# A change to a kernel

A Trainium2 kernel in raw Bass. Each change is traced through the code before it is run; then its result is given, and at the end why.

## The inputs

From the reference program:

~~~python
kernel_name = 'mk_adj_resnorm_d2_adj_r2_f175dc'
_drawn_inputs = setup_inputs
def setup_inputs(seed: int=0):
    np.random.seed(seed)
    _w = jnp.asarray
    def _rec_inputs():
        import jax
        import jax.numpy as jnp
        _gk = jax.random.key(seed)
        x = 7.22e-05 + 1 * jax.random.normal(jax.random.fold_in(_gk, 1), (4096, 256), jnp.float32)
        _w = (1.0 + jnp.arange(4096, dtype=jnp.float32)) ** (-0.5)
        _w = _w / _w.mean()
        _pij = jnp.clip(0.00195312 * _w[:, None] * _w[None, :], 0.0, 1.0)
        _a = jax.random.uniform(jax.random.fold_in(_gk, 2), (4096, 4096)) < _pij
        _a = jnp.logical_or(_a, jnp.eye(4096, dtype=bool))
        _af = _a.astype(jnp.float32)
        _af = _af * jax.random.uniform(jax.random.fold_in(_gk, 3), (4096, 4096), jnp.float32, 0.05, 1)
        adj = _af
        return (x, adj)
    x, adj = _rec_inputs()
    def _L0_gnn_setup():
        import jax, jax.numpy as jnp
        import numpy as np
        N, NFEAT, NHID = (8192, 256, 256)
        def _gc_layer(x, adj, W):
            support = adj @ x
            h = jnp.concatenate([x, support], axis=1)
            return h @ W
        key = jax.random.key(seed)
        k1, k2, k3, k4 = jax.random.split(key, 4)
        x = jax.random.normal(k1, (N, NFEAT), dtype=jnp.float32)
        adj = jax.random.uniform(k2, (N, N), dtype=jnp.float32)
        stdv1 = 1.0 / np.sqrt(NHID)
        W1 = jax.random.uniform(k3, (2 * NFEAT, NHID), dtype=jnp.float32, minval=-stdv1, maxval=stdv1)
        W2 = jax.random.uniform(k4, (2 * NHID, NHID), dtype=jnp.float32, minval=-stdv1, maxval=stdv1)
        return {'x': x, 'adj': adj, 'W1': W1, 'W2': W2}
    _L0_gnn_all = _L0_gnn_setup()
    _L0_gnn_in = {k: v for k, v in _L0_gnn_all.items() if k in ('W1', 'W2')}
    del _L0_gnn_all
    def _L1_gnn_setup():
        import jax, jax.numpy as jnp
        import numpy as np
        N = 4096
        D_IN = 256
        D_OUT = 256
        EDGE_P = 0.004
        def _xavier_uniform(key, fan_in, fan_out):
            bound = np.sqrt(6.0 / (fan_in + fan_out))
            return jax.random.uniform(key, (fan_in, fan_out), jnp.float32, -bound, bound)
        key = jax.random.key(seed)
        kx, ks, kw, ku = jax.random.split(key, 4)
        x = jax.random.normal(kx, (N, D_IN), dtype=jnp.float32)
        S = (jax.random.uniform(ks, (N, N), dtype=jnp.float32) < EDGE_P).astype(jnp.float32)
        W = _xavier_uniform(kw, D_IN, D_OUT)
        U = _xavier_uniform(ku, D_OUT, D_OUT)
        return {'x': x, 'S': S, 'W': W, 'U': U}
    _L1_gnn_all = _L1_gnn_setup()
    _L1_gnn_in = {k: v for k, v in _L1_gnn_all.items() if k in ('W', 'U')}
    del _L1_gnn_all
    return {'x': x, 'adj': adj, 'L0_gnn_W1': _L0_gnn_in['W1'], 'L0_gnn_W2': _L0_gnn_in['W2'], 'L1_gnn_W': _L1_gnn_in['W'], 'L1_gnn_U': _L1_gnn_in['U']}
def setup_inputs(seed=0):
    import zlib
    import numpy as np
    out = dict(_drawn_inputs(seed))
    spreads = {}
    factors = {}
    for name, (base, spread) in spreads.items():
        noise = np.random.default_rng([zlib.crc32(name.encode()), seed]).standard_normal(out[name].shape)
        drawn = base * np.exp(spread * noise) if base else spread * noise
        out[name] = jnp.asarray(drawn.astype(out[name].dtype))
    for name, factor in factors.items():
        out[name] = (out[name] * factor).astype(out[name].dtype)
    return out
~~~

## The kernel

This version passes the check below. Parts that the changes do not touch are left out, as marked.

~~~python
from contextlib import ExitStack
import concourse.bass as bass
from concourse import mybir
F32 = mybir.dt.float32
F32R = mybir.dt.float32r
BF16 = mybir.dt.bfloat16
ALU = mybir.AluOpType
ACT = mybir.ActivationFunctionType
AX = mybir.AxisListType
ds = bass.ds
P = 128
N = 4096
D = 256
FT = D // P
ROWS = 512
NB = N // ROWS
NT = N // P
TPB = ROWS // P
STEPS = 16
RAW = 4
CH = 512
NC = N // CH
HI, LO = 0, 1
EPS = 1e-5
BIG = 1e30
def is_static(v):
    return isinstance(v, int)
def convolution(nc, layer, keep, adjT, src_dram, x_rows, hT_dram, x1_dram):
# ... lines 29 to 31 left out
    W, WA, ident = keep["W"][layer], keep["WA"], keep["ident"]
    with ExitStack() as ctx:
        def sb(name, shape, dt):
            return ctx.enter_context(nc.sbuf_tensor(f"{name}{layer}", shape, dt))
        def ps(name):
            return ctx.enter_context(nc.psum_tensor(f"{name}{layer}", [P, 512], F32))
        def sem(name):
            return ctx.enter_context(nc.semaphore(f"{name}{layer}"))
        raw = sb("adj_raw", [P, RAW, 2 * ROWS], F32)
        adj = sb("adj_parts", [P, 2, 2, 2, ROWS], F32R)
# ... lines 42 to 52 left out
        proj_done, turn_done = sem("proj_done"), sem("turn_done")
# ... lines 54 to 64 left out
            y_ready, stats_ready, mv_ready = sem("y_ready"), sem("stats_ready"), sem("mv_ready")
            veps_ready, rstd_ready, x1_ready = sem("veps_ready"), sem("rstd_ready"), sem("x1_ready")
            x1T_hi, x1T_lo, att_done = sem("x1T_hi"), sem("x1T_lo"), sem("att_done")
        LAG = 1 if first else 2
        def walk(eng, step):
            for b in range(2):
                for j in range(STEPS):
                    step(b, j)
            with eng.Fori(2, NB) as b:
                for j in range(STEPS):
                    step(b, j)
            for b in range(NB, NB + LAG):
                for j in range(STEPS):
                    step(b, j)
        def live(b):
            return not is_static(b) or 0 <= b < NB
# ... lines 81 to 83 left out
            def step(b, j):
                e = b - 1
                if live(b):
                    g = STEPS * b + j
                    if not is_static(b) or g >= RAW:
                        sp.wait_ge(adj_lo, g - RAW + 1)
                    sp.dma_start(raw[:, j % RAW, :], adjT[ds(g, 1), :, :].rearrange("o p n -> (o p) n"))\
                        .then_inc(raw_in[j % RAW], 16)
                if not live(e):
                    return
                if j == 0:
                    if not is_static(e) or e >= 1:
                        sp.wait_ge(src_lo, e)
                    sp.dma_start(src_raw[:, :, :].rearrange("p f n -> p (f n)"),
                                 src_dram[ds(e, 1), :, :].rearrange("o p n -> (o p) n")).then_inc(src_in, 16)
                if not first and j in (1, 3, 5, 7):
                    k = j // 2
                    n = TPB * e + k
                    if not is_static(e) or n >= 2:
                        sp.wait_ge(y_ready, n - 1)
                    sp.dma_start(xn[:, k % 2, :], x_rows[ds(n, 1), :, :].rearrange("o p n -> (o p) n"))\
                        .then_inc(x_in[k % 2], 16)
            walk(sp, step)
        @block.gpsimd
        def _(pool):
            if first:
                return
            with pool.Fori(0, NB) as e:
                for k in range(TPB):
                    n = TPB * e + k
                    pool.wait_ge(veps_ready, n + 1)
                    nc.gpsimd.tensor_tensor(rstd[:, k % 2, :], veps[:, k % 2, :], keep["neg_half"][:, :],
                                            ALU.pow).then_inc(rstd_ready, 1)
        @block.scalar
        def _(act):
            def step(b, j):
# ... lines 120 to 151 left out
                if first:
# ... lines 153 to 163 left out
                    if j == 12:
                        for r in range(2):
                            act.wait_ge(turn_done, 2 * e + r + 1)
                            nc.scalar.activation(made[:, ds(TPB * e + 2 * r, 2), HI, :],
                                                 turnP[r][:, :].rearrange("p (t n) -> p t n", t=2),
                                                 ACT.Copy).then_inc(made_hi, 1)
                else:
                    if j in (7, 9, 11, 13):
# ... lines 172 to 176 left out
                    if j == 14:
                        act.wait_ge(turn_done, TPB * e + TPB)
                        if not is_static(e) or e >= 1:
                            act.wait_ge(outT_out, 16 * e)
                            act.wait_ge(x1T_lo, e)
                        for f in range(FT):
                            nc.scalar.activation(outT[:, f, :], turnP[f][:, :], ACT.Copy).then_inc(outT_ready, 1)
                        act.wait_ge(outT_ready, 2 * e + 2)
                        act.wait_ge(proj_done, TPB * e + TPB)
                        nc.scalar.activation(src[:, :, HI, :], outT[:, :, :], ACT.Copy).then_inc(x1T_hi, 1)
                        act.dma_start(hT_dram[ds(e, 1), :, :].rearrange("o p n -> (o p) n"),
                                      outT[:, :, :].rearrange("p f n -> p (f n)")).then_inc(outT_out, 16)
            walk(act, step)
            act.wait_ge(outT_out, 16 * NB)
            if not first:
                for s in range(2):
                    act.wait_ge(x1_out[s], 16 * NT // 2)
        @block.vector
        def _(dve):
            def low(out, value, high):
                return nc.vector.tensor_tensor(out, value, high, ALU.subtract)
            def step(b, j):
                e = b - 1
                if live(b):
                    g = STEPS * b + j
                    dve.wait_ge(adj_hi, g + 1)
                    low(adj[:, j % 2, LO, :, :], raw[:, j % RAW, :].rearrange("p (t n) -> p t n", t=2),
                        adj[:, j % 2, HI, :, :].bitcast(F32)).then_inc(adj_lo, 1)
                if not first and j == 2 and live(b - 2):
                    w = b - 2
                    for r in range(2):
                        dve.wait_ge(made_hi, 2 * w + r + 1)
                        low(made[:, ds(TPB * w + 2 * r, 2), LO, :],
                            projP[r][:, :].rearrange("p (t n) -> p t n", t=2),
                            made[:, ds(TPB * w + 2 * r, 2), HI, :].bitcast(F32)).then_inc(made_lo, 1)
                if not live(e):
                    return
                if j == 0:
                    for f in range(FT):
                        dve.wait_ge(agg_hi, 2 * e + f + 1)
                        low(agg[:, f, LO, :], aggP[f][:, :], agg[:, f, HI, :].bitcast(F32)).then_inc(agg_lo, 1)
                if j == 3:
                    dve.wait_ge(src_hi, e + 1)
                    low(src[:, :, LO, :], src_raw[:, :, :], src[:, :, HI, :].bitcast(F32)).then_inc(src_lo, 1)
                if first:
                    if j == 12:
                        for r in range(2):
                            dve.wait_ge(made_hi, 2 * e + r + 1)
                            low(made[:, ds(TPB * e + 2 * r, 2), LO, :],
                                turnP[r][:, :].rearrange("p (t n) -> p t n", t=2),
                                made[:, ds(TPB * e + 2 * r, 2), HI, :].bitcast(F32)).then_inc(made_lo, 1)
                    return
                if j in (5, 7, 9, 11):
                    k = (j - 5) // 2
                    n, s = TPB * e + k, k % 2
                    dve.wait_ge(proj_done, n + 1)
                    dve.wait_ge(x_in[s], 16 * (TPB // 2 * e + k // 2 + 1))
                    nc.vector.scalar_tensor_tensor(out=y[:, s, :], in0=projP[s][:, 0:D], scalar=0.0,
                                                   in1=xn[:, s, :], op0=ALU.max, op1=ALU.add).then_inc(y_ready, 1)
                    dve.wait_ge(y_ready, n + 1)
                    nc.vector.bn_stats(stats[:, s, :], y[:, s, :]).then_inc(stats_ready, 1)
                    dve.wait_ge(stats_ready, n + 1)
                    nc.vector.memset(tick[:, :], 0.0)
                    nc.vector.bn_aggr(mv[:, s, :], stats[:, s, :]).then_inc(mv_ready, 1)
                    dve.wait_ge(mv_ready, n + 1)
                    nc.vector.tensor_scalar_add(veps[:, s, :], mv[:, s, 1:2], EPS).then_inc(veps_ready, 1)
                if j in (6, 8, 10, 12):
                    k = (j - 6) // 2
                    n, s = TPB * e + k, k % 2
                    dve.wait_ge(rstd_ready, n + 1)
                    if not is_static(e) or n >= 2:
                        dve.wait_ge(x1_out[s], 16 * (TPB // 2 * e + k // 2))
                        dve.wait_ge(turn_done, n - 1)
                    nc.vector.tensor_scalar(x1[:, s, :], y[:, s, :], mv[:, s, 0:1], rstd[:, s, :],
                                            ALU.subtract, ALU.mult).then_inc(x1_ready, 1)
                if j == 15:
                    dve.wait_ge(x1T_hi, e + 1)
                    low(src[:, :, LO, :], outT[:, :, :], src[:, :, HI, :].bitcast(F32)).then_inc(x1T_lo, 1)
            walk(dve, step)
        @block.tensor
        def _(pe):
            def three(out, stat, mov, start, stop):
                nc.tensor.matmul(out, stat(HI), mov(HI), start=start, stop=False)
                nc.tensor.matmul(out, stat(HI), mov(LO), start=False, stop=False)
                return nc.tensor.matmul(out, stat(LO), mov(HI), start=False, stop=stop)
            def step(b, j):
                e = b - 1
                if live(b):
# ... lines 265 to 280 left out
                if first:
# ... lines 282 to 292 left out
                    if j == 10:
                        for r in range(2):
# ... lines 295 to 297 left out
                            for q in range(2):
                                for f in range(FT):
                                    i = 2 * r + q
                                    last = nc.tensor.transpose(turnP[r][:, q * D + f * P:q * D + (f + 1) * P],
                                                               outT[:, f, i * P:(i + 1) * P], ident[:, :])
                            last.then_inc(turn_done, 1)
                    return
                if j in (3, 5, 7, 9):
# ... lines 306 to 310 left out
                    if k >= 2:
                        pe.wait_ge(y_ready, n - 1)
                    elif not is_static(e) or e >= 1:
                        pe.wait_ge(made_lo, 2 * e - 1 + k)
# ... lines 315 to 319 left out
                if j in (6, 8, 10, 12):
# ... lines 321 to 325 left out
                    for f in range(FT):
                        last = nc.tensor.transpose(turnP[f][:, k * P:(k + 1) * P],
                                                   x1[:, k % 2, f * P:(f + 1) * P], ident[:, :])
                    last.then_inc(turn_done, 1)
                if j == 15:
                    pe.wait_ge(x1T_lo, e + 1)
                    pe.wait_ge(y_ready, TPB * e + TPB)
                    for r in range(2):
                        for q in range(2):
# ... lines 335 to 341 left out
def setup(nc, keep, x_nodes, w1, w2, wa, waT, uT, m_dram):
    with ExitStack() as ctx:
        def sb(name, shape, dt):
            return ctx.enter_context(nc.sbuf_tensor(name, shape, dt))
        def sem(name):
            return ctx.enter_context(nc.semaphore(name))
        XS = 4
        NX = NT // XS
# ... lines 350 to 354 left out
        zP = ctx.enter_context(nc.psum_tensor("zP", [P, FT, D], F32))
        mP = ctx.enter_context(nc.psum_tensor("mP", [P, FT, D], F32))
# ... lines 357 to 363 left out
        @block.sync
        def _(sp):
            for i in range(NX):
                sp.dma_start(x_raw[:, i, :, :], x_nodes[:, i * XS:(i + 1) * XS, :]).then_inc(x_in[i], 16)
        @block.gpsimd
        def _(pool):
            nc.gpsimd.memset(keep["ident"][:, :], 0.0).then_inc(zeroed, 1)
            nc.gpsimd.memset(keep["neg_half"][:, :], -0.5).then_inc(done, 1)
            pool.wait_ge(zeroed, 1)
            nc.gpsimd.affine_select(out=keep["ident"][:, :], in_=keep["ident"][:, :], compare_op=ALU.not_equal,
                                    fill=1.0, base=0, pattern=[[-1, P]], channel_multiplier=1).then_inc(done, 1)
        @block.scalar
        def _(act):
# ... lines 377 to 382 left out
            nc.scalar.activation(W1[:, :, HI, :], w_raw[:, 0:2, :, :].rearrange("p a f n -> p (a f) n"),
                                 ACT.Copy).then_inc(w_hi, 1)
            nc.scalar.activation(W2[:, :, HI, :], w_raw[:, 2:4, :, :].rearrange("p a f n -> p (a f) n"),
                                 ACT.Copy).then_inc(w_hi, 1)
            nc.scalar.activation(WA[:, :, HI, :], w_raw[:, 4, :, :], ACT.Copy).then_inc(w_hi, 1)
            for i in range(NX):
                act.wait_ge(x_in[i], 16)
                nc.scalar.activation(X[:, i * XS:(i + 1) * XS, HI, :], x_raw[:, i, :, :],
                                     ACT.Copy).then_inc(x_hi, 1)
            act.wait_ge(m_done, 1)
            nc.scalar.activation(m[:, :, :], mP[:, :, :], ACT.Copy).then_inc(m_ready, 1)
            act.wait_ge(m_ready, 1)
            act.dma_start(m_dram, m[:, :, :]).then_inc(m_out, 16)
            act.wait_ge(m_out, 16)
        @block.vector
        def _(dve):
            sub = ALU.subtract
            dve.wait_ge(z_done, 1)
            nc.vector.tensor_copy(z[:, :, :], zP[:, :, :]).then_inc(z_ready, 1)
            dve.wait_ge(w_hi, 3)
            for out, value in ((W1, w_raw[:, 0:2, :, :].rearrange("p a f n -> p (a f) n")),
# ... lines 404 to 426 left out
def attention(nc, keep, adj_dram, x1T_dram, x1_dram, m_dram, out):
    H, XT = keep["X"], keep["H"].rearrange("p t h n -> p (t h n)").rearrange("p (f h n) -> p f h n", f=FT, h=2)
    ident = keep["ident"]
    SLOTS = 16
    BODY = 16
    LAST = NT * NC
    with ExitStack() as ctx:
        def sb(name, shape, dt):
            return ctx.enter_context(nc.sbuf_tensor(name, shape, dt))
        def ps(name, shape=(P, 512)):
            return ctx.enter_context(nc.psum_tensor(name, list(shape), F32))
        def sem(name):
            return ctx.enter_context(nc.semaphore(name))
        adj = sb("adj", [P, SLOTS, CH], F32)
        pm = sb("pm", [P, NC, CH], F32)
        bias = sb("bias", [P, 2, CH], BF16)
        turned = sb("turned", [P, 2, 2, CH], F32R)
        M = sb("score_m", [P, FT, 2, D], F32R)
        strip = sb("strip", [P, (2 * NC - 1) * P], BF16)
        q = sb("q", [P, FT, 2, 2 * P], F32R)
        mx, sums = sb("mx", [P, 2, NC], F32), sb("sums", [P, 2, NC], F32)
        mrow, nmax = sb("mrow", [P, 2, 1], F32), sb("nmax", [P, 2, 1], F32)
        rsum, rinv = sb("rsum", [P, 2, 1], F32), sb("rinv", [P, 2, 1], F32)
        tick = sb("tick_att", [P, 1], F32)
        cross = sb("cross", [P, D], F32)
        both = sb("both", [P, D], F32)
# ... lines 453 to 457 left out
        scoreP = [ps(f"scoreP{i}") for i in range(4)]
        turnP = [ps("turn_att0"), ps("turn_att1")]
        accP = ps("accP")
        qP = ps("qP", (P, FT, 2 * P))
# ... lines 462 to 468 left out
        q_done, q_hi, q_lo = sem("q_done"), sem("q_hi"), sem("q_lo")
        diag_added, bias_ready = sem("diag_added"), sem("bias_ready")
        scores_done, masked, mrow_ready, nmax_ready = (sem(n) for n in
                                                       ("scores_done", "masked", "mrow_ready", "nmax_ready"))
        exp_done, weighted, turn_done = sem("exp_done"), sem("weighted"), sem("turn_att_done")
        turned_hi, turned_lo, av_done = sem("turned_hi"), sem("turned_lo"), sem("av_done")
        cross_ready, acc_read, rsum_ready, rinv_ready = (sem(n) for n in
                                                         ("cross_ready", "acc_read", "rsum_ready", "rinv_ready"))
        y_ready, stats_ready, mv_ready = sem("y_att_ready"), sem("stats_att_ready"), sem("mv_att_ready")
        veps_ready, rstd_ready, fin_ready = sem("veps_att_ready"), sem("rstd_att_ready"), sem("fin_ready")
        def walk(eng, step, tail=BODY + 1):
            for s in range(BODY):
                step(0, s)
            with eng.Fori(1, NT // 2 - 1) as k:
                for s in range(BODY):
                    step(k, s)
            for s in range(BODY + tail):
                step(NT // 2 - 1 + s // BODY, s % BODY)
        def live(k, s, back):
            return not is_static(k) or 0 <= BODY * k + s - back < LAST
        block = ctx.enter_context(nc.Block())
        @block.sync
        def _(sp):
            def adj_load(k, s8):
                w = SLOTS // 2 * k + s8
                sp.dma_start(adj[:, 2 * s8:2 * s8 + 2, :].rearrange("p c n -> p (c n)"),
                             adj_dram[ds(w, 1), :, :].rearrange("o p n -> (o p) n")).then_inc(adj_in[s8], 16)
            def x1_load(n, s):
                sp.dma_start(x1[:, s, :], x1_dram[ds(n, 1), :, :].rearrange("o p n -> (o p) n"))\
                    .then_inc(x1_in[s], 16)
            def stage(c):
                r = c % 4
                sp.dma_start(adj[:, 8 + 2 * r:10 + 2 * r, :], x1T_dram[c, :, :]
                             .rearrange("p (f n) -> p f n", f=FT)).then_inc(xt_in[r], 16)
            sp.dma_start(m_raw, m_dram).then_inc(m_in, 16)
            stage(0)
            stage(1)
# ... lines 506 to 509 left out
            for c in range(4, NC):
                sp.wait_ge(xt_lo, c - 3)
                stage(c)
            for n in range(2):
                x1_load(n, n)
            for s8 in range(4, 8):
                sp.wait_ge(xt_lo, s8 + 1)
                adj_load(0, s8)
            def store(n, s):
                sp.wait_ge(fin_ready, n + 1)
                sp.dma_start(out[ds(n, 1), :, :].rearrange("o p n -> (o p) n"), fin[:, s, :])\
                    .then_inc(out_sent[s], 16)
            with sp.Fori(1, NT // 2) as k:
                for s8 in range(8):
                    sp.wait_ge(weighted, 16 * k + 2 * s8 - 14)
                    adj_load(k, s8)
                    if s8 == 7:
                        for u in range(2):
                            store(2 * k - 2 + u, u)
                            sp.wait_ge(y_ready, 2 * k - 1 + u)
                            x1_load(2 * k + u, u)
            for n in (NT - 2, NT - 1):
                store(n, n % 2)
            for s in range(2):
                sp.wait_ge(out_sent[s], 16 * NT // 2)
        @block.gpsimd
        def _(pool):
            def diag(k, s, ahead):
                p, s = k + (s + ahead) // BODY, (s + ahead) % BODY
                u, c = s // NC, s % NC
                pool.wait_ge(adj_in[s // 2], 16 * (p + 1))
                col = s * CH + (p % 2) * (2 * P) + u * P
                off = (NC - 1 - c) * P + (p // 2) * P
                at = adj[:, :, :].rearrange("p c n -> p (c n)")[:, ds(col, P)]
                nc.gpsimd.tensor_tensor(at, at, strip[:, ds(off, P)], ALU.add).then_inc(diag_added, 1)
            def step(k, s):
                if live(k, s, 7):
                    t = BODY * k + s - 7
                    a = (s - 7) % BODY
                    pool.wait_ge(exp_done, t + 1)
                    nc.gpsimd.tensor_tensor(pm[:, a % NC, :], pm[:, a % NC, :], adj[:, a, :], ALU.mult)\
                        .then_inc(weighted, 1)
                if live(k, s, -4):
                    diag(k, s, 4)
                if s % NC == 3 and (not is_static(k) or 0 <= 2 * k + s // NC - 2 < NT):
                    n = 2 * k + s // NC - 2
                    r = s // NC
                    pool.wait_ge(veps_ready, n + 1)
                    nc.gpsimd.tensor_tensor(rstd[:, r, :], veps[:, r, :], keep["neg_half"][:, :], ALU.pow)\
                        .then_inc(rstd_ready, 1)
            nc.gpsimd.memset(strip[:, :], 0.0).then_inc(zeroed, 1)
            pool.wait_ge(zeroed, 1)
            mid = strip[:, (NC - 1) * P:NC * P]
# ... lines 563 to 568 left out
        @block.scalar
        def _(act):
            def xt_high(c):
                act.wait_ge(xt_in[c % 4], 16 * (c // 4 + 1))
                nc.scalar.activation(XT[:, :, HI, c * CH:(c + 1) * CH],
                                     adj[:, 8 + 2 * (c % 4):10 + 2 * (c % 4), :], ACT.Copy).then_inc(xt_hi, 1)
            def q_high(pair):
                act.wait_ge(q_done, pair + 1)
                nc.scalar.activation(q[:, :, HI, :], qP[:, :, :], ACT.Copy).then_inc(q_hi, 1)
            def step(k, s):
                if is_static(k) and k == 0 and s + 2 < NC:
                    xt_high(s + 2)
                if s == 15 and (not is_static(k) or k + 1 < NT // 2):
                    act.wait_ge(scores_done, BODY * k + BODY)
                    q_high(k + 1)
                if live(k, s, 7):
                    t, a = BODY * k + s - 7, (s - 7) % BODY
                    u, c = a // NC, a % NC
                    if c == 0:
                        m = 2 * k + (s - 7) // NC
                        act.wait_ge(nmax_ready, m + 1)
                    nc.scalar.activation(pm[:, c, :], pm[:, c, :], ACT.Exp, bias=nmax[:, u, :],
                                         accum_out=sums[:, u, c:c + 1]).then_inc(exp_done, 1)
                if live(k, s, 8):
                    t, c = BODY * k + s - 8, s % NC
                    act.wait_ge(turn_done, t + 1)
                    if not is_static(k) or t >= 2:
                        act.wait_ge(av_done, t - 1)
                    nc.scalar.activation(turned[:, c % 2, HI, :], turnP[c % 2][:, :], ACT.Copy)\
                        .then_inc(turned_hi, 1)
                if s % NC == 1 and (not is_static(k) or 0 <= 2 * k + s // NC - 2 < NT):
                    n = 2 * k + s // NC - 2
                    act.wait_ge(av_done, NC * n + NC)
                    if not is_static(k) or n >= 1:
                        act.wait_ge(acc_read, n)
                    nc.scalar.activation(cross[:, :], accP[:, D:2 * D], ACT.Copy).then_inc(cross_ready, 1)
            act.wait_ge(m_in, 16)
            nc.scalar.activation(M[:, :, HI, :], m_raw, ACT.Copy).then_inc(m_hi, 1)
            xt_high(0)
            q_high(0)
            xt_high(1)
            walk(act, step)
        @block.vector
        def _(dve):
            def low(out, value, high):
                return nc.vector.tensor_tensor(out, value, high, ALU.subtract)
            def xt_low(c):
                dve.wait_ge(xt_hi, c + 1)
                low(XT[:, :, LO, c * CH:(c + 1) * CH], adj[:, 8 + 2 * (c % 4):10 + 2 * (c % 4), :],
                    XT[:, :, HI, c * CH:(c + 1) * CH].bitcast(F32)).then_inc(xt_lo, 1)
            def q_low(pair):
                dve.wait_ge(q_hi, pair + 1)
                low(q[:, :, LO, :], qP[:, :, :], q[:, :, HI, :].bitcast(F32)).then_inc(q_lo, 1)
            def mask_bias(k, s, ahead):
                t, a = BODY * k + s + ahead, (s + ahead) % BODY
                if not is_static(k) or t >= 2:
                    dve.wait_ge(masked, t - 1)
                dve.wait_ge(diag_added, t + 1)
                nc.vector.tensor_scalar(bias[:, a % 2, :], adj[:, a, :], 0.0, -BIG, ALU.is_le, ALU.mult)\
                    .then_inc(bias_ready, 1)
            def step(k, s):
                if is_static(k) and k == 0 and s + 2 < NC:
                    xt_low(s + 2)
                if live(k, s, -1):
                    mask_bias(k, s, 1)
                if live(k, s, 0):
                    t, u, c = BODY * k + s, s // NC, s % NC
                    dve.wait_ge(scores_done, t + 1)
                    dve.wait_ge(bias_ready, t + 1)
                    if is_static(k) and t == 0:
                        dve.wait_ge(m_lo, 1)
                    if not is_static(k) or t >= NC:
                        dve.wait_ge(turn_done, t - NC + 1)
                    if not is_static(k) or t >= 1:
                        dve.wait_ge(masked, t)
                    nc.vector.memset(tick[:, :], 0.0)
                    nc.vector.tensor_tensor_reduce(out=pm[:, c, :], in0=scoreP[s % 4][:, :], in1=bias[:, s % 2, :],
                                                   scale=1.0, scalar=-2.0 * BIG, op0=ALU.add, op1=ALU.max,
                                                   accum_out=mx[:, u, c:c + 1]).then_inc(masked, 1)
                    if c == NC - 1:
                        m = 2 * k + u
                        dve.wait_ge(masked, t + 1)
                        nc.vector.reduce_max(mrow[:, u, :], mx[:, u, :], AX.X).then_inc(mrow_ready, 1)
                        dve.wait_ge(mrow_ready, m + 1)
                        nc.vector.tensor_scalar_mul(nmax[:, u, :], mrow[:, u, :], -1.0).then_inc(nmax_ready, 1)
                if s == 15 and (not is_static(k) or k + 1 < NT // 2):
                    q_low(k + 1)
                if live(k, s, 8):
                    t, c = BODY * k + s - 8, s % NC
                    dve.wait_ge(turned_hi, t + 1)
                    low(turned[:, c % 2, LO, :], turnP[c % 2][:, :], turned[:, c % 2, HI, :].bitcast(F32))\
                        .then_inc(turned_lo, 1)
                if s % NC == 1 and (not is_static(k) or 0 <= 2 * k + s // NC - 2 < NT):
                    n, r = 2 * k + s // NC - 2, s // NC
                    dve.wait_ge(cross_ready, n + 1)
                    nc.vector.tensor_tensor(both[:, :], accP[:, 0:D], cross[:, :], ALU.add).then_inc(acc_read, 1)
                    nc.vector.reduce_sum(rsum[:, r, :], sums[:, r, :], AX.X).then_inc(rsum_ready, 1)
                    dve.wait_ge(rsum_ready, n + 1)
                    nc.vector.reciprocal(rinv[:, r, :], rsum[:, r, :]).then_inc(rinv_ready, 1)
                    dve.wait_ge(rinv_ready, n + 1)
                    dve.wait_ge(acc_read, n + 1)
                    dve.wait_ge(x1_in[r], 16 * k)
                    nc.vector.scalar_tensor_tensor(out=y[:, :], in0=both[:, :], scalar=rinv[:, r, :],
                                                   in1=x1[:, r, :], op0=ALU.mult, op1=ALU.add).then_inc(y_ready, 1)
                    dve.wait_ge(y_ready, n + 1)
                    nc.vector.bn_stats(stats[:, r, :], y[:, :]).then_inc(stats_ready, 1)
                    dve.wait_ge(stats_ready, n + 1)
                    nc.vector.memset(tick[:, :], 0.0)
                    nc.vector.bn_aggr(mv[:, r, :], stats[:, r, :]).then_inc(mv_ready, 1)
                    dve.wait_ge(mv_ready, n + 1)
                    nc.vector.tensor_scalar_add(veps[:, r, :], mv[:, r, 1:2], EPS).then_inc(veps_ready, 1)
                if s % NC == 5 and (not is_static(k) or 0 <= 2 * k + s // NC - 2 < NT):
                    n, r = 2 * k + s // NC - 2, s // NC
                    dve.wait_ge(rstd_ready, n + 1)
                    if not is_static(k) or n >= 2:
                        dve.wait_ge(out_sent[r], 16 * (k - 1))
                    nc.vector.tensor_scalar(fin[:, r, :], y[:, :], mv[:, r, 0:1], rstd[:, r, :],
                                            ALU.subtract, ALU.mult).then_inc(fin_ready, 1)
            dve.wait_ge(m_hi, 1)
            low(M[:, :, LO, :], m_raw, M[:, :, HI, :].bitcast(F32)).then_inc(m_lo, 1)
            xt_low(0)
            q_low(0)
            xt_low(1)
            mask_bias(0, 0, 0)
            walk(dve, step)
        @block.tensor
        def _(pe):
            def three(out, stat, mov, start, stop):
                nc.tensor.matmul(out, stat(HI), mov(HI), start=start, stop=False)
                nc.tensor.matmul(out, stat(HI), mov(LO), start=False, stop=False)
                return nc.tensor.matmul(out, stat(LO), mov(HI), start=False, stop=stop)
            def q_pair(pair):
                for o in range(FT):
                    for f in range(FT):
                        last = three(qP[:, o, :], lambda h: M[:, f, h, o * P:(o + 1) * P],
                                     lambda h: XT[:, f, h, ds(2 * P * pair, 2 * P)], f == 0, f == FT - 1)
                last.then_inc(q_done, 1)
            def step(k, s):
                if live(k, s, 0):
                    t, u, c = BODY * k + s, s // NC, s % NC
                    if s == 0:
                        pe.wait_ge(q_lo, k + 1)
                    if is_static(k) and k == 0 and s < NC:
                        pe.wait_ge(xt_lo, s + 1)
                    if not is_static(k) or t >= 4:
                        pe.wait_ge(masked, t - 3)
                    for f in range(FT):
                        last = three(scoreP[s % 4][:, :], lambda h: q[:, f, h, u * P:(u + 1) * P],
                                     lambda h: XT[:, f, h, c * CH:(c + 1) * CH], f == 0, f == FT - 1)
                    last.then_inc(scores_done, 1)
                if s == 13 and (not is_static(k) or k + 1 < NT // 2):
                    pe.wait_ge(q_lo, k + 1)
                    q_pair(k + 1)
                if live(k, s, 8):
                    t, c = BODY * k + s - 8, s % NC
                    pe.wait_ge(weighted, t + 1)
                    if not is_static(k) or t >= 2:
                        pe.wait_ge(turned_lo, t - 1)
                    for i in range(CH // P):
                        last = nc.tensor.transpose(turnP[c % 2][:, i * P:(i + 1) * P],
                                                   pm[:, c, i * P:(i + 1) * P], ident[:, :])
                    last.then_inc(turn_done, 1)
                if live(k, s, 9):
                    t, c = BODY * k + s - 9, (s - 9) % NC
                    pe.wait_ge(turned_lo, t + 1)
                    if c == 0:
                        m = 2 * k + (s - 9) // NC
                        if not is_static(k) or m >= 1:
                            pe.wait_ge(acc_read, m)
                    for i in range(CH // P):
                        j = c * (CH // P) + i
                        at = slice(i * P, (i + 1) * P)
                        nc.tensor.matmul(accP[:, :], turned[:, c % 2, HI, at],
                                         H[:, j, :, :].rearrange("p h n -> p (h n)"),
                                         start=j == 0, stop=False)
                        last = nc.tensor.matmul(accP[:, 0:D], turned[:, c % 2, LO, at], H[:, j, HI, :],
                                                start=False, stop=j == NT - 1)
                    last.then_inc(av_done, 1)
            pe.wait_ge(m_lo, 1)
            pe.wait_ge(xt_lo, 1)
            q_pair(0)
            walk(pe, step)
def build(nc, x_nodes, x_rows, xT, adjT, adjN, w1, w2, wa, waT, uT, out):
    h1T = nc.dram_tensor("h1T", (NB, P, FT * ROWS), F32, kind="Internal").ap()
    x1T = nc.dram_tensor("x1T", (NB, P, FT * ROWS), F32, kind="Internal").ap()
    x1 = nc.dram_tensor("x1d", (NT, P, D), F32, kind="Internal").ap()
    m = nc.dram_tensor("md", (P, FT, D), F32, kind="Internal").ap()
    with ExitStack() as ctx:
        def sb(where, name, shape, dt):
            return where.enter_context(nc.sbuf_tensor(name, shape, dt))
# ... lines 759 to 761 left out
            "ident": sb(ctx, "ident", [P, P], F32),
# ... lines 763 to 773 left out
def kernel(x, adj, L0_gnn_W1, L0_gnn_W2, L1_gnn_W, L1_gnn_U):
# ... lines 775 to 777 left out
    x, adj = np.asarray(x), np.asarray(adj)
# ... lines 779 to 794 left out
    args = [nc.dram_tensor(n, a.shape, mybir.dt.from_np(a.dtype), kind="ExternalInput").ap()
            for n, a in arrays.items()]
    out = nc.dram_tensor("out", (NT, P, D), F32, kind="ExternalOutput").ap()
# ... lines 798 to 801 left out
~~~

## The check

Each version is built for the chip and then run in the instruction-level simulator with its race detector on. The run must end, and the outputs must be finite and agree with the reference within bounds. A version can fail by a data race, a semaphore race, a deadlock, NaN or inf, wrong values, a read of memory that it has not written, or a refusal by the build. The simulator fills memory that was never written with NaN and refuses most reads of bytes that still belong to an earlier tile.

## Change 1, to the kernel above

~~~diff
--- before.py
+++ after.py
@@ -438,7 +438,7 @@
         def sem(name):
             return ctx.enter_context(nc.semaphore(name))
         adj = sb("adj", [P, SLOTS, CH], F32)
-        pm = sb("pm", [P, NC, CH], F32)
+        pm = sb("pm", [P, NC + 1, CH], F32)
         bias = sb("bias", [P, 2, CH], BF16)
         turned = sb("turned", [P, 2, 2, CH], F32R)
         M = sb("score_m", [P, FT, 2, D], F32R)
@@ -476,7 +476,9 @@
                                                          ("cross_ready", "acc_read", "rsum_ready", "rinv_ready"))
         y_ready, stats_ready, mv_ready = sem("y_att_ready"), sem("stats_att_ready"), sem("mv_att_ready")
         veps_ready, rstd_ready, fin_ready = sem("veps_att_ready"), sem("rstd_att_ready"), sem("fin_ready")
-        def walk(eng, step, tail=BODY + 1):
+        def slot(a):
+            return NC if a == 2 * NC - 1 else a % NC
+        def walk(eng, step, tail=BODY + 2):
             for s in range(BODY):
                 step(0, s)
             with eng.Fori(1, NT // 2 - 1) as k:
@@ -519,17 +521,24 @@
                 sp.wait_ge(fin_ready, n + 1)
                 sp.dma_start(out[ds(n, 1), :, :].rearrange("o p n -> (o p) n"), fin[:, s, :])\
                     .then_inc(out_sent[s], 16)
-            with sp.Fori(1, NT // 2) as k:
+            def turnover(n, u):
+                store(n, u)
+                sp.wait_ge(y_ready, n + 1)
+                x1_load(n + 2, u)
+            def pair(k):
                 for s8 in range(8):
                     sp.wait_ge(weighted, 16 * k + 2 * s8 - 14)
                     adj_load(k, s8)
+                    if s8 == 3 and (not is_static(k) or k >= 2):
+                        turnover(2 * k - 3, 1)
                     if s8 == 7:
-                        for u in range(2):
-                            store(2 * k - 2 + u, u)
-                            sp.wait_ge(y_ready, 2 * k - 1 + u)
-                            x1_load(2 * k + u, u)
-            for n in (NT - 2, NT - 1):
-                store(n, n % 2)
+                        turnover(2 * k - 2, 0)
+            pair(1)
+            with sp.Fori(2, NT // 2) as k:
+                pair(k)
+            turnover(NT - 3, 1)
+            store(NT - 2, 0)
+            store(NT - 1, 1)
             for s in range(2):
                 sp.wait_ge(out_sent[s], 16 * NT // 2)
         @block.gpsimd
@@ -543,15 +552,15 @@
                 at = adj[:, :, :].rearrange("p c n -> p (c n)")[:, ds(col, P)]
                 nc.gpsimd.tensor_tensor(at, at, strip[:, ds(off, P)], ALU.add).then_inc(diag_added, 1)
             def step(k, s):
-                if live(k, s, 7):
-                    t = BODY * k + s - 7
-                    a = (s - 7) % BODY
+                if live(k, s, 8):
+                    t = BODY * k + s - 8
+                    a = (s - 8) % BODY
                     pool.wait_ge(exp_done, t + 1)
-                    nc.gpsimd.tensor_tensor(pm[:, a % NC, :], pm[:, a % NC, :], adj[:, a, :], ALU.mult)\
+                    nc.gpsimd.tensor_tensor(pm[:, slot(a), :], pm[:, slot(a), :], adj[:, a, :], ALU.mult)\
                         .then_inc(weighted, 1)
                 if live(k, s, -4):
                     diag(k, s, 4)
-                if s % NC == 3 and (not is_static(k) or 0 <= 2 * k + s // NC - 2 < NT):
+                if s % NC == 4 and (not is_static(k) or 0 <= 2 * k + s // NC - 2 < NT):
                     n = 2 * k + s // NC - 2
                     r = s // NC
                     pool.wait_ge(veps_ready, n + 1)
@@ -572,31 +581,35 @@
                 act.wait_ge(xt_in[c % 4], 16 * (c // 4 + 1))
                 nc.scalar.activation(XT[:, :, HI, c * CH:(c + 1) * CH],
                                      adj[:, 8 + 2 * (c % 4):10 + 2 * (c % 4), :], ACT.Copy).then_inc(xt_hi, 1)
-            def q_high(pair):
+            def q_high(pair, u):
                 act.wait_ge(q_done, pair + 1)
-                nc.scalar.activation(q[:, :, HI, :], qP[:, :, :], ACT.Copy).then_inc(q_hi, 1)
+                at = slice(u * P, (u + 1) * P)
+                nc.scalar.activation(q[:, :, HI, at], qP[:, :, at], ACT.Copy).then_inc(q_hi, 1)
             def step(k, s):
                 if is_static(k) and k == 0 and s + 2 < NC:
                     xt_high(s + 2)
-                if s == 15 and (not is_static(k) or k + 1 < NT // 2):
-                    act.wait_ge(scores_done, BODY * k + BODY)
-                    q_high(k + 1)
-                if live(k, s, 7):
-                    t, a = BODY * k + s - 7, (s - 7) % BODY
+                if s == 12 and (not is_static(k) or k + 1 < NT // 2):
+                    act.wait_ge(scores_done, BODY * k + NC)
+                    q_high(k + 1, 0)
+                if s == 1 and (not is_static(k) or 1 <= k < NT // 2):
+                    act.wait_ge(scores_done, BODY * k)
+                    q_high(k, 1)
+                if live(k, s, 8):
+                    t, a = BODY * k + s - 8, (s - 8) % BODY
                     u, c = a // NC, a % NC
                     if c == 0:
-                        m = 2 * k + (s - 7) // NC
+                        m = 2 * k + (s - 8) // NC
                         act.wait_ge(nmax_ready, m + 1)
-                    nc.scalar.activation(pm[:, c, :], pm[:, c, :], ACT.Exp, bias=nmax[:, u, :],
+                    nc.scalar.activation(pm[:, slot(a), :], pm[:, slot(a), :], ACT.Exp, bias=nmax[:, u, :],
                                          accum_out=sums[:, u, c:c + 1]).then_inc(exp_done, 1)
-                if live(k, s, 8):
-                    t, c = BODY * k + s - 8, s % NC
+                if live(k, s, 9):
+                    t, c = BODY * k + s - 9, (s - 9) % NC
                     act.wait_ge(turn_done, t + 1)
                     if not is_static(k) or t >= 2:
                         act.wait_ge(av_done, t - 1)
                     nc.scalar.activation(turned[:, c % 2, HI, :], turnP[c % 2][:, :], ACT.Copy)\
                         .then_inc(turned_hi, 1)
-                if s % NC == 1 and (not is_static(k) or 0 <= 2 * k + s // NC - 2 < NT):
+                if s % NC == 2 and (not is_static(k) or 0 <= 2 * k + s // NC - 2 < NT):
                     n = 2 * k + s // NC - 2
                     act.wait_ge(av_done, NC * n + NC)
                     if not is_static(k) or n >= 1:
@@ -605,7 +618,8 @@
             act.wait_ge(m_in, 16)
             nc.scalar.activation(M[:, :, HI, :], m_raw, ACT.Copy).then_inc(m_hi, 1)
             xt_high(0)
-            q_high(0)
+            q_high(0, 0)
+            q_high(0, 1)
             xt_high(1)
             walk(act, step)
         @block.vector
@@ -616,9 +630,10 @@
                 dve.wait_ge(xt_hi, c + 1)
                 low(XT[:, :, LO, c * CH:(c + 1) * CH], adj[:, 8 + 2 * (c % 4):10 + 2 * (c % 4), :],
                     XT[:, :, HI, c * CH:(c + 1) * CH].bitcast(F32)).then_inc(xt_lo, 1)
-            def q_low(pair):
-                dve.wait_ge(q_hi, pair + 1)
-                low(q[:, :, LO, :], qP[:, :, :], q[:, :, HI, :].bitcast(F32)).then_inc(q_lo, 1)
+            def q_low(pair, u):
+                dve.wait_ge(q_hi, 2 * pair + u + 1)
+                at = slice(u * P, (u + 1) * P)
+                low(q[:, :, LO, at], qP[:, :, at], q[:, :, HI, at].bitcast(F32)).then_inc(q_lo, 1)
             def mask_bias(k, s, ahead):
                 t, a = BODY * k + s + ahead, (s + ahead) % BODY
                 if not is_static(k) or t >= 2:
@@ -637,12 +652,13 @@
                     dve.wait_ge(bias_ready, t + 1)
                     if is_static(k) and t == 0:
                         dve.wait_ge(m_lo, 1)
-                    if not is_static(k) or t >= NC:
-                        dve.wait_ge(turn_done, t - NC + 1)
+                    back = 2 * NC if c == NC - 1 else NC
+                    if not is_static(k) or t >= back:
+                        dve.wait_ge(turn_done, t - back + 1)
                     if not is_static(k) or t >= 1:
                         dve.wait_ge(masked, t)
                     nc.vector.memset(tick[:, :], 0.0)
-                    nc.vector.tensor_tensor_reduce(out=pm[:, c, :], in0=scoreP[s % 4][:, :], in1=bias[:, s % 2, :],
+                    nc.vector.tensor_tensor_reduce(out=pm[:, slot(s), :], in0=scoreP[s % 4][:, :], in1=bias[:, s % 2, :],
                                                    scale=1.0, scalar=-2.0 * BIG, op0=ALU.add, op1=ALU.max,
                                                    accum_out=mx[:, u, c:c + 1]).then_inc(masked, 1)
                     if c == NC - 1:
@@ -651,14 +667,16 @@
                         nc.vector.reduce_max(mrow[:, u, :], mx[:, u, :], AX.X).then_inc(mrow_ready, 1)
                         dve.wait_ge(mrow_ready, m + 1)
                         nc.vector.tensor_scalar_mul(nmax[:, u, :], mrow[:, u, :], -1.0).then_inc(nmax_ready, 1)
-                if s == 15 and (not is_static(k) or k + 1 < NT // 2):
-                    q_low(k + 1)
-                if live(k, s, 8):
-                    t, c = BODY * k + s - 8, s % NC
+                if s == 12 and (not is_static(k) or k + 1 < NT // 2):
+                    q_low(k + 1, 0)
+                if s == 1 and (not is_static(k) or 1 <= k < NT // 2):
+                    q_low(k, 1)
+                if live(k, s, 9):
+                    t, c = BODY * k + s - 9, (s - 9) % NC
                     dve.wait_ge(turned_hi, t + 1)
                     low(turned[:, c % 2, LO, :], turnP[c % 2][:, :], turned[:, c % 2, HI, :].bitcast(F32))\
                         .then_inc(turned_lo, 1)
-                if s % NC == 1 and (not is_static(k) or 0 <= 2 * k + s // NC - 2 < NT):
+                if s % NC == 2 and (not is_static(k) or 0 <= 2 * k + s // NC - 2 < NT):
                     n, r = 2 * k + s // NC - 2, s // NC
                     dve.wait_ge(cross_ready, n + 1)
                     nc.vector.tensor_tensor(both[:, :], accP[:, 0:D], cross[:, :], ALU.add).then_inc(acc_read, 1)
@@ -677,7 +695,7 @@
                     nc.vector.bn_aggr(mv[:, r, :], stats[:, r, :]).then_inc(mv_ready, 1)
                     dve.wait_ge(mv_ready, n + 1)
                     nc.vector.tensor_scalar_add(veps[:, r, :], mv[:, r, 1:2], EPS).then_inc(veps_ready, 1)
-                if s % NC == 5 and (not is_static(k) or 0 <= 2 * k + s // NC - 2 < NT):
+                if s % NC == 6 and (not is_static(k) or 0 <= 2 * k + s // NC - 2 < NT):
                     n, r = 2 * k + s // NC - 2, s // NC
                     dve.wait_ge(rstd_ready, n + 1)
                     if not is_static(k) or n >= 2:
@@ -687,7 +705,8 @@
             dve.wait_ge(m_hi, 1)
             low(M[:, :, LO, :], m_raw, M[:, :, HI, :].bitcast(F32)).then_inc(m_lo, 1)
             xt_low(0)
-            q_low(0)
+            q_low(0, 0)
+            q_low(0, 1)
             xt_low(1)
             mask_bias(0, 0, 0)
             walk(dve, step)
@@ -706,8 +725,8 @@
             def step(k, s):
                 if live(k, s, 0):
                     t, u, c = BODY * k + s, s // NC, s % NC
-                    if s == 0:
-                        pe.wait_ge(q_lo, k + 1)
+                    if s == 0 or s == NC:
+                        pe.wait_ge(q_lo, 2 * k + u + 1)
                     if is_static(k) and k == 0 and s < NC:
                         pe.wait_ge(xt_lo, s + 1)
                     if not is_static(k) or t >= 4:
@@ -716,23 +735,24 @@
                         last = three(scoreP[s % 4][:, :], lambda h: q[:, f, h, u * P:(u + 1) * P],
                                      lambda h: XT[:, f, h, c * CH:(c + 1) * CH], f == 0, f == FT - 1)
                     last.then_inc(scores_done, 1)
-                if s == 13 and (not is_static(k) or k + 1 < NT // 2):
-                    pe.wait_ge(q_lo, k + 1)
+                if s == 10 and (not is_static(k) or k + 1 < NT // 2):
+                    pe.wait_ge(q_lo, 2 * k + 2)
                     q_pair(k + 1)
-                if live(k, s, 8):
-                    t, c = BODY * k + s - 8, s % NC
+                if live(k, s, 9):
+                    t, a = BODY * k + s - 9, (s - 9) % BODY
+                    c = a % NC
                     pe.wait_ge(weighted, t + 1)
                     if not is_static(k) or t >= 2:
                         pe.wait_ge(turned_lo, t - 1)
                     for i in range(CH // P):
                         last = nc.tensor.transpose(turnP[c % 2][:, i * P:(i + 1) * P],
-                                                   pm[:, c, i * P:(i + 1) * P], ident[:, :])
+                                                   pm[:, slot(a), i * P:(i + 1) * P], ident[:, :])
                     last.then_inc(turn_done, 1)
-                if live(k, s, 9):
-                    t, c = BODY * k + s - 9, (s - 9) % NC
+                if live(k, s, 10):
+                    t, c = BODY * k + s - 10, (s - 10) % NC
                     pe.wait_ge(turned_lo, t + 1)
                     if c == 0:
-                        m = 2 * k + (s - 9) // NC
+                        m = 2 * k + (s - 10) // NC
                         if not is_static(k) or m >= 1:
                             pe.wait_ge(acc_read, m)
                     for i in range(CH // P):
~~~

### Trace

1. Hunks in order.
- `pm` grows from `NC` to `NC + 1` slots of 2048 bytes per partition.
- `slot(a)` is new; the tail of `walk` goes from 17 to 18.
- sync: `turnover` and `pair`; pair 1 is peeled from the `Fori`, and odd-row stores move to `s8 == 3` of the next pair.
- gpsimd: the multiply goes to lag 8 with `slot(a)`; the pow goes to `s % NC == 4`.
- scalar: `q_high` is split into halves at s=12 and s=1; Exp goes to lag 8, `turned` HI to lag 9, the `cross` copy to `s % NC == 2`.
- vector: `q_low` is split the same way; the `turn_done` wait uses `back`; `turned` LO goes to lag 9, the `accP` read to `s % NC == 2`, `fin` to 6.
- tensor: the `q_lo` wait is doubled, `q_pair` moves to s=10, transposes go to lag 9, the accumulation to lag 10.

2. Slots. For a=0..7, `slot` gives 0..7; for a=8..14 it gives 0..6; for a=15 it gives 8. Slot 7 belongs to tiles 7, 23, 39 and slot 8 to tiles 15, 31. So `back = 2 * NC if c == NC - 1 else NC` names the previous user of each slot: tile 16 (slot 0) waits for tile 8, tile 23 waits for tile 7. Exp, multiply and transpose all index through the same function with their own lag. The bytes of slot 8 are first written by the vector engine at tile 15, before Exp of tile 15. Indexing holds. The growth is only 2 KiB per partition, and the whole total cannot be formed from the printed lines.

3. Row maximum before Exp. Exp of tile 0 sits at scalar step 8 behind `act.wait_ge(nmax_ready, m + 1)` with m=0. The vector engine produces nmax at its step 7, whose tile 7 needs scores 7 only. For tile 8, m = 0 + 8//8... with lag 8, s=0 of k=1 gives m = 2 + (0-8)//8 = 1, so nmax_ready 2, made at vector step 15. The numbers agree.

4. Vector step 8 (tile 8, slot 0) waits `turn_done` >= 1. The transpose of tile 0 is at tensor step 9. Can the tensor engine get there? Step 9 scores wait `masked` >= 6, which holds; the transpose waits `weighted` >= 1 from pool step 8, which needs Exp 0. None needs vector step 8 to finish. So the vector engine now legitimately runs one tensor step behind: tile t of the vector engine needs tensor step t+1. This is new; the old lag 8 put that transpose in tensor step t. Every tensor wait on the vector engine therefore needs rechecking.

5. Tensor waits for the score path. Step t+1 waits `masked >= t-2`, supplied by vector step t-3 or earlier: fine. The transpose of tile t-8 waits `turned_lo >= t-9`, that is tile t-10, lowered at vector step t-1: fine. The accumulation in tensor step t handles tile t-10 and waits `turned_lo >= t-9`, also vector step t-1: fine.

6. The q halves. At s=10 `q_pair(1)` waits `q_lo` >= 2, met by the prologue. Scalar step 12 needs `scores_done` 8 and `q_done` 2, both available. `q_low(1, 0)` makes `q_lo` 3 at vector step 12; tensor step 16 waits 2*1+0+1 = 3. Second half: `q_low(1, 1)` at vector step 17 gives 4, awaited at tensor step 24. Vector step 17 waits `turn_done` >= 10, tile 9, transposed in tensor step 18 before the accumulation there. No cycle.

7. A question on the same split: `q_high(0, 0)` is followed directly by `q_high(0, 1)`, while `q_low(0, 0)` starts on `q_hi` 1. `qP` is 2*256*4 = 2048 bytes, one bank, so a scalar read and a vector read of it have no order. The Trainium skill's page on PSUM, the Partial Sum Buffer, counts read against read in one bank and quadrant between those engines as a collision. Whether the simulator's detector counts two reads is not shown by the code. This stays a possible B fault.

8. Another tensor wait on the vector engine is `pe.wait_ge(acc_read, m)`. With lag 10, c is 0 at s=10 and s=2. At k=0, s=10, m=0 and the static form skips it. At k=1, s=2 (step 18): m = 2 + (2-10)//8 = 1, so it waits `acc_read` >= 1. In that step, before this wait, the tensor engine has transposed tile 9, bringing `turn_done` to 10.

9. Who raises `acc_read` to 1? The vector block at `s % NC == 2` with n = 2k + s//NC - 2 = 0, which is k=1, s=2, again step 18. In that step it stands after the `live(k, s, 0)` part. That part has t=18, c=2, `back` = 8, and executes `dve.wait_ge(turn_done, t - back + 1)`, that is 11. The eleventh increment is the transpose of tile 10, in tensor step 19.

10. The tensor queue is in program order: step 19 lies behind the accumulation of step 18, which waits for `acc_read` 1. The vector queue holds `acc_read` behind the `turn_done` 11 wait. Tensor waits for vector, vector waits for tensor. Can another producer break it? `turn_done` is incremented only by those transposes, and `acc_read` only by the `both` add. The extra slot helps only for c == 7, and tile 18 has c == 2.

11. Comparison with the old lags: step 17 of the tensor engine transposed tile 9 and then waited `acc_read` 1; vector step 17 asked for `turn_done` 10, already given in that same tensor step. The shift by one moved both sides but left `back` at 8 for c=2, and so removed the slack.

12. Sync: at the blockage `weighted` can reach about 11, so `pair(1)` simply waits; it touches neither semaphore. For n=1, `turnover(1, 1)` in pair 2 waits `fin_ready` 2; it is never reached. `x1_in[r]` 16*k counts stay consistent.

13. Weighing. The cycle at step 18 depends on no timing and occurs in every schedule, at the first `Fori` trip. The unordered reads of the `qP` bank come earlier but collide only if they overlap and if two reads are flagged. The forecast is that the run stops with tensor on `acc_read` 1 and vector on `turn_done` 11.

Verdict before the run: it deadlocks (chance of passing: 3 in 100).

### Result

The version failed with a data race.

~~~text
PsumBankConflict: PSUM bank conflict (core 0): DVE READ(qP) and the earlier Activation READ(qP) both use PSUM bank 7, partitions 0-31, and nothing orders them: the earlier instruction is Activation instruction #446 and engine DVE is only synchronized with Activation instructions through #445.
Prior Instruction I-4341 : ACT Activation wait:S[q_done]>=1 out=[dt.float32r@q_set+128:[[1024, 128], [512, 2], [1, 128]]] in=[dt.float32@qP_set+128:[[512, 128], [256, 2], [1, 128]], 0, 1, 0] func=ActivationFunctionType.Copy  update:S[q_hi]++1
Current Instruction I-4654 : DVE TensorTensor wait:S[q_hi]>=1 out=[dt.float32r@q_set+256:[[1024, 128], [512, 2], [1, 128]]] in=[dt.float32@qP_set:[[512, 128], [256, 2], [1, 128]], dt.float32@q_set:[[1024, 128], [512, 2], [1, 128]]] op=AluOpType.subtract  update:S[q_lo]++1
~~~

## Trying a fix

Step 7 names it: I-4341 is q_high(0, 1), Activation #446; I-4654 is q_low(0, 0), whose q_hi wait of 1 covers only #445. The vector prologue must wait for q_hi 2. Steps 8 to 11's cycle also needs cutting, by reading accP one vector step earlier.

~~~diff
--- before.py
+++ after.py
@@ -677,5 +677,5 @@
                     low(turned[:, c % 2, LO, :], turnP[c % 2][:, :], turned[:, c % 2, HI, :].bitcast(F32))\
                         .then_inc(turned_lo, 1)
-                if s % NC == 2 and (not is_static(k) or 0 <= 2 * k + s // NC - 2 < NT):
+                if s % NC == 1 and (not is_static(k) or 0 <= 2 * k + s // NC - 2 < NT):
                     n, r = 2 * k + s // NC - 2, s // NC
                     dve.wait_ge(cross_ready, n + 1)
@@ -706,4 +706,5 @@
             low(M[:, :, LO, :], m_raw, M[:, :, HI, :].bitcast(F32)).then_inc(m_lo, 1)
             xt_low(0)
+            dve.wait_ge(q_hi, 2)
             q_low(0, 0)
             q_low(0, 1)
~~~

Both prologue scalar reads now precede either vector read. Later halves are ordered: `nmax_ready` at scalar s=0 follows `q_low` at s=12. Vector step 17 now raises `acc_read` to 1 before tile 18 waits for `turn_done` 11. Its `cross_ready` needs scalar step 18, hence `turn_done` 10 and `av_done` 8, both available before the tensor engine's `acc_read` wait. The risk is an ordering fault that the early stop hid, perhaps involving left-out lines. Chance of passing: 88 in 100.

The patched version passed the check.

The run confirms that the patched version passes; it was not run on a chip. The `q_hi` wait cures the reported race, giving up only the prologue overlap of `q_low(0, 0)` with `q_high(0, 1)`. The `accP` move returns one vector line to `s % NC == 1`, so tile 18's masking now follows that read. No run showed the deadlock or tested either hunk alone, so the need for the move rests on reading steps 8 to 10 against the code, not on a run.

## Why change 1 failed

The rule is stated by the message and by the Trainium skill's page on PSUM, the Partial Sum Buffer: two engines on one bank and quadrant at once collide, reads against reads and disjoint columns included. Before the change, one full-width scalar copy was the only scalar read of `qP` for each pair, and `q_low` waited for its increment. On a chip, harm comes whenever the reads overlap: the page reports error 1004 and wrong data.

The trace in hindsight. Step 7 found the exact pair but left it as "a possible B fault", saying that whether the detector counts two reads "is not shown by the code". Step 13 then required real overlap in time. The message faults the pair because "nothing orders them", with no overlap required, and the page cited in step 7 counts read against read. The missing order lay in the prologue, long before step 18.

Steps 8 to 10 recount correctly. No run reached that deadlock: the race stopped the first one, and the patched version no longer has the cycle.

Step 12 is off by one: Exp and multiply of tile 11 can still run, so `weighted` reaches 12.

To carry over. When one PSUM copy is split into parts that another engine also reads, check that every two accesses by different engines to one bank and quadrant are ordered, by a wait on either side, reads against reads and disjoint columns included. Rank such an unordered pair in the prologue ahead of a deadlock in the loop.
